# A change to a kernel

A Trainium2 kernel in Tile for eight cores. Each change is traced through the code before it is run; then its result is given, and at the end why.

## The inputs

From the reference program:

~~~python
kernel_name = 'mk_prb_d1_jaxref_r8_0222c1'
~~~

The reference program's inputs, by name, type and shape, before any split over the cores:

~~~text
L0_attn_q_input: bfloat16 [4, 512, 256]
L0_attn_Wq: bfloat16 [256, 256]
L0_attn_bq: bfloat16 [256]
L0_attn_Wk: bfloat16 [16, 256]
L0_attn_bk: bfloat16 [16]
L0_attn_Wv: bfloat16 [16, 256]
L0_attn_bv: bfloat16 [16]
L0_attn_Wo: bfloat16 [256, 256]
L0_attn_bo: bfloat16 [256]
L0_ffn_w_router: bfloat16 [256, 32]
L0_ffn_corr_bias: bfloat16 [32]
L0_ffn_gate_w: bfloat16 [32, 256, 176]
L0_ffn_up_w: bfloat16 [32, 256, 176]
L0_ffn_down_w: bfloat16 [32, 176, 256]
L0_ffn_sh_gate_w: bfloat16 [256, 352]
L0_ffn_sh_up_w: bfloat16 [256, 352]
L0_ffn_sh_down_w: bfloat16 [352, 256]
~~~

## The kernel

This version passes the check below.

~~~python
import concourse.bass as bass
import concourse.tile as tile
from concourse import mybir
from concourse.masks import make_identity
BF = mybir.dt.bfloat16
F32 = mybir.dt.float32
ALU = mybir.AluOpType
ACT = mybir.ActivationFunctionType
AX = mybir.AxisListType
T = 512
NT = 4
D = 256
E = 32
EL = 16
M = 176
NH = 8
JG = 11
JR = 2 * JG
JT = JR + 2
SAFE2 = 4900.0
ALL8 = [list(range(8))]
PE, DVE, ACTE, POOL, SP = (mybir.EngineType.PE, mybir.EngineType.DVE, mybir.EngineType.Activation, mybir.EngineType.Pool, mybir.EngineType.SP)
def input_shard_spec():
    b = ("core_a", "core_b")
    return {
        "L0_attn_q_input": (b, None, None),
        "L0_attn_Wq": ("hbm", None),
        "L0_attn_bq": ("hbm",),
        "L0_attn_Wo": (None, "hbm"),
        "L0_ffn_gate_w": ("hbm", None, None),
        "L0_ffn_up_w": ("hbm", None, None),
        "L0_ffn_down_w": ("hbm", None, None),
        "L0_ffn_sh_gate_w": (None, "hbm"),
        "L0_ffn_sh_up_w": (None, "hbm"),
        "L0_ffn_sh_down_w": ("hbm", None),
    }
def kernel(tc, ins, outs):
    nc = tc.nc
    out = outs[0]
    x_d = ins["L0_attn_q_input"]
    with (
        tc.sbuf_pool(name="const", bufs=1) as cp,
        tc.sbuf_pool(name="wts", bufs=1) as wp,
        tc.sbuf_pool(name="act", bufs=1) as ap,
        tc.sbuf_pool(name="small", bufs=1) as sp,
        tc.sbuf_pool(name="work", bufs=4) as kp,
        tc.manual_schedule(),
    ):
        x_sb = ap.tile([128, NT, D], BF, name="x_sb")
        xr = x_d[0, :, :].rearrange("(n p) d -> p n d", p=128)
        wq_sb = wp.tile([128, D], BF, name="wq_sb")
        wkv_sb = wp.tile([32, D], BF, name="wkv_sb")
        wr = wp.tile([128, 2, E], BF, name="wr")
        gw = wp.tile([128, 2, EL + 1, M], BF, name="gw")
        uw = wp.tile([128, 2, EL + 1, M], BF, name="uw")
        dw = wp.tile([128, JT, D], BF, name="dw")
        cbias = wp.tile([128, E], BF, name="cbias")
        wo_sb = wp.tile([128, 2, 128], BF, name="wo_sb")
        bo_b = wp.tile([128, D], BF, name="bo_b")
        nc.sync.dma_start(out=x_sb[:, 0:2, :], in_=xr[:, 0:2, :])
        nc.scalar.dma_start(out=x_sb[:, 2:4, :], in_=xr[:, 2:4, :])
        nc.sync.dma_start(out=wq_sb[:], in_=ins["L0_attn_Wq"][:, :])
        nc.scalar.dma_start(out=wkv_sb[0:16, :], in_=ins["L0_attn_Wk"][:, :])
        nc.gpsimd.dma_start(out=wkv_sb[16:32, :], in_=ins["L0_attn_Wv"][:, :])
        nc.scalar.preload_act_table_set("natural_log_exp_and_others")
        nc.sync.dma_start(out=gw[:, :, EL, :], in_=ins["L0_ffn_sh_gate_w"][:, :].rearrange("(p k) m -> p k m", k=2))
        nc.sync.dma_start(out=uw[:, :, EL, :], in_=ins["L0_ffn_sh_up_w"][:, :].rearrange("(p k) m -> p k m", k=2))
        bv_b = wp.tile([128, 17], BF, name="bv_b")
        nc.sync.dma_start(out=wr[:], in_=ins["L0_ffn_w_router"][:, :].rearrange("(p k) e -> p k e", k=2))
        nc.sync.dma_start(out=bv_b[:, 0:16], in_=ins["L0_attn_bv"][:].partition_broadcast(128))
        nc.sync.dma_start(out=cbias[:], in_=ins["L0_ffn_corr_bias"][:].partition_broadcast(128))
        for g in range(2):
            for w, nm in ((gw, "L0_ffn_gate_w"), (uw, "L0_ffn_up_w")):
                for k in range(2):
                    nc.sync.dma_start(out=w[:, k, g * 8 : (g + 1) * 8, :],
                                      in_=ins[nm][g * 8 : (g + 1) * 8, :, :].rearrange("e (p k) m -> k p e m", k=2)[k])
        for g in range(2):
            nc.sync.dma_start(out=dw[:, g * JG : (g + 1) * JG, :],
                              in_=ins["L0_ffn_down_w"][g * 8 : (g + 1) * 8, :, :].rearrange("e m h -> (e m) h").rearrange("(p j) h -> p j h", j=JG))
        nc.sync.dma_start(out=dw[:, JR, :], in_=ins["L0_ffn_sh_down_w"][0:128, :])
        nc.gpsimd.memset(dw[:, JR + 1, :], 0.0)
        nc.sync.dma_start(out=dw[0:48, JR + 1, :], in_=ins["L0_ffn_sh_down_w"][128:176, :])
        wqT = wp.tile([128, 2, 2, 4, 32], BF, name="wqT")
        wkT = wp.tile([128, 2, 4, 32], BF, name="wkT")
        wvT = wp.tile([128, 2, 17], BF, name="wvT")
        bq_r = wp.tile([1, 2, 4, 32], BF, name="bq_r")
        bk_r = wp.tile([1, 4, 32], BF, name="bk_r")
        ones = cp.tile([128, 128], BF, name="ones")
        eps = sp.tile([128, 1], F32, name="eps")
        nc.vector.memset(ones[:], 1.0)
        nc.vector.memset(wqT[:], 0.0)
        nc.vector.memset(bq_r[:], 0.0)
        nc.vector.memset(bk_r[:], 0.0)
        nc.vector.memset(bk_r[:, :, 16:17], 1.0)
        nc.vector.memset(bv_b[:, 16:17], 1.0)
        nc.vector.memset(eps[:], 1e-5)
        nc.vector.memset(wkT[:], 0.0)
        nc.vector.memset(wvT[:], 0.0)
        kz = ap.tile([128, 4, T], BF, name="kz")
        kf = ap.tile([128, T], BF, name="kf")
        nc.vector.memset(kz[:], 0.0)
        ident = cp.tile([128, 128], BF, name="ident")
        make_identity(nc, ident[:])
        nc.gpsimd.dma_start(out=bq_r[:, :, :, 0:16], in_=ins["L0_attn_bq"][:].rearrange("(o s j d) -> o (s j) d", o=1, s=2, j=4))
        nc.gpsimd.dma_start(out=bk_r[:, :, 0:16], in_=ins["L0_attn_bk"][:].unsqueeze(0).unsqueeze(0).broadcast_to([1, 4, 16]))
        hsel = sp.tile([128, 4], BF, name="hsel")
        nc.gpsimd.memset(hsel[:], 0.0)
        for j in range(4):
            nc.gpsimd.memset(hsel[32 * j : 32 * j + 32, j : j + 1], 1.0)
        nmask = cp.tile([128, 128], F32, name="nmask")
        nc.gpsimd.memset(nmask[:], 0.0)
        nc.gpsimd.affine_select(out=nmask[:], in_=nmask[:], pattern=[[-1, 128]], base=0, channel_multiplier=1,
                                compare_op=ALU.is_gt, fill=-1e30)
        mpad = ap.tile([128, NT, 4, 32], BF, name="mpad")
        nc.gpsimd.memset(mpad[:], 0.0)
        nc.gpsimd.dma_start(out=wo_sb[:], in_=ins["L0_attn_Wo"][:, :].rearrange("(n p) h -> p n h", p=128))
        nc.gpsimd.dma_start(out=bo_b[:], in_=ins["L0_attn_bo"][:].partition_broadcast(128))
        shw = wp.tile([128, 2, 128], BF, name="shw")
        nc.gpsimd.memset(shw[:], 0.0)
        nc.gpsimd.tensor_copy(out=shw[:, :, 0:48], in_=gw[:, :, EL, 128:176])
        nc.gpsimd.tensor_copy(out=shw[:, :, 64:112], in_=uw[:, :, EL, 128:176])
        pid = nc.gpsimd.partition_id()
        e_lo = (pid % 2) * EL
        stats = sp.tile([128, NT, 6], F32, name="stats")
        mv = sp.tile([128, NT, 2], F32, name="mv")
        rstd = sp.tile([128, NT], F32, name="rstd")
        xn = ap.tile([128, NT, D], BF, name="xn")
        xnT = ap.tile([128, 2, T], BF, name="xnT")
        xT = ap.tile([128, 2, T], BF, name="xT")
        qT = ap.tile([128, 2, T], BF, name="qT")
        sq = ap.tile([128, 3, T], BF, name="sq")
        v1 = ap.tile([128, NT, 17], BF, name="v1")
        woT = wp.tile([128, D], BF, name="woT")
        bcol = sp.tile([128, 3], F32, name="bcol")
        lgs = sp.tile([128, NT + 1, E], F32, name="lgs")
        flag = sp.tile([128, 1], mybir.dt.int32, name="flag")
        at = ap.tile([128, NT, 128], BF, name="at")
        hT = ap.tile([128, JT, T], BF, name="hT")
        nc.gpsimd.memset(hT[:, JR + 1, :], 0.0)
        cB = ap.tile([128, 2, T], BF, name="cB")
        mrow = sp.tile([128, NT, 4], F32, name="mrow")
        def square(eng, i, t):
            eng.tensor_tensor(out=sq[:, i, :], in0=t, in1=t, op=ALU.mult)
        with tc.psum_pool(name="ps_p", bufs=1) as pp:
            xn_ps = [pp.tile([128, 2, 2, 128], BF, name=f"xn_ps{m}", tag="ab"[m]) for m in range(2)]
            warm = pp.tile([128, T], F32, name="warm", tag="c")
            xt_ps = [pp.tile([128, 2, 2, 128], BF, name="xt_ps0", tag="d")]
            b_ps = pp.tile([128, 3], F32, name="b_ps", tag="e")
            q0 = [pp.tile([128, 256], F32, name="q0_ps0", tag="f")]
            xt_ps.append(pp.tile([128, 2, 2, 128], BF, name="xt_ps1", tag="g"))
            w_ps = pp.tile([128, 2, 256], BF, name="w_ps", tag="h")
            def warmup(n):
                for i in range(n):
                    nc.tensor.matmul(warm[:], lhsT=ones[:], rhs=ones[:].unsqueeze(1).broadcast_to([128, 4, 128]), start=True, stop=True)
            def xt(m):
                for n in (2 * m, 2 * m + 1):
                    for k in range(2):
                        nc.tensor.transpose(xt_ps[m][:, n % 2, k, :], x_sb[:, n, k::2], ident[:])
            def xtcopy(m):
                nc.vector.tensor_copy(
                    out=xT[:, :, m * 256 : (m + 1) * 256].rearrange("p k (n t) -> p n k t", n=2), in_=xt_ps[m][:])
            def rs(m):
                r2 = rstd[:, 2 * m : 2 * m + 2]
                nc.scalar.activation(out=r2, in_=mv[:, 2 * m : 2 * m + 2, 1], func=ACT.Ln, bias=eps[:])
                nc.scalar.activation(out=r2, in_=r2, func=ACT.Exp, scale=-0.5)
            def xnorm(m):
                for n in (2 * m, 2 * m + 1):
                    nc.vector.tensor_scalar(out=xn[:, n, :], in0=x_sb[:, n, :], scalar1=mv[:, n, 0:1], scalar2=rstd[:, n : n + 1],
                                            op0=ALU.subtract, op1=ALU.mult)
            def xnt(m):
                for n in (2 * m, 2 * m + 1):
                    for k in range(2):
                        nc.tensor.transpose(xn_ps[m][:, n % 2, k, :], xn[:, n, k::2], ident[:])
                nc.vector.tensor_copy(
                    out=xnT[:, :, m * 256 : (m + 1) * 256].rearrange("p k (n t) -> p n k t", n=2), in_=xn_ps[m][:])
            def kcopy(eng, m, t):
                o = kf[:, m * 256 : (m + 1) * 256]
                if eng is nc.scalar:
                    nc.scalar.activation(out=o, in_=t, func=ACT.Identity, bias=bcol[:, 2:3])
                else:
                    eng.tensor_scalar(out=o, in0=t, scalar1=bcol[:, 2:3], scalar2=None, op0=ALU.add)
            def kzcopy(j, lo, hi):
                p = slice(32 * j, 32 * j + 32)
                nc.vector.tensor_copy(out=kz[p, j, lo:hi], in_=kf[p, lo:hi])
            def qcopy(eng, s, lo, hi, t):
                if eng is nc.scalar:
                    nc.scalar.activation(out=qT[:, s, lo:hi], in_=t, func=ACT.Identity, scale=0.25, bias=bcol[:, s : s + 1])
                else:
                    eng.tensor_scalar(out=qT[:, s, lo:hi], in0=t, scalar1=0.25, scalar2=bcol[:, s : s + 1], op0=ALU.mult, op1=ALU.add)
            def proj(t, w, lo, hi):
                for k in range(2):
                    nc.tensor.matmul(t, lhsT=w[:, k].rearrange("p j d -> p (j d)"), rhs=xnT[:, k, lo:hi], start=(k == 0), stop=(k == 1))
            warmup(5)
            for m in range(2):
                for n in (2 * m, 2 * m + 1):
                    nc.vector.bn_stats(out=stats[:, n, :], in_=x_sb[:, n, :])
                for n in (2 * m, 2 * m + 1):
                    nc.vector.bn_aggr(out=mv[:, n, :], in_=stats[:, n, :])
            xt(0)
            rs(0)
            rs(1)
            warmup(1)
            for k in range(2):
                nc.tensor.transpose(w_ps[:, k, 0:128], wq_sb[:, k::2], ident[:])
                nc.tensor.transpose(w_ps[:, k, 128:160], wkv_sb[:, k::2], ident[0:32, 0:32])
            xt(1)
            xnorm(0)
            nc.vector.tensor_copy(out=wkT[:, :, :, 0:16], in_=w_ps[:, :, 128:144].unsqueeze(2).broadcast_to([128, 2, 4, 16]))
            nc.scalar.copy(out=wqT[:, :, :, :, 0:16].rearrange("p k s j d -> p k (s j) d"),
                           in_=w_ps[:, :, 0:128].rearrange("p k (a d) -> p k a d", d=16))
            nc.scalar.preload_act_table_set("exp_and_others")
            xnorm(1)
            warmup(1)
            xnt(0)
            for s in range(2):
                nc.tensor.matmul(b_ps[:, s : s + 1], lhsT=bq_r[:, s, :, :].rearrange("o j d -> o (j d)"), rhs=ones[0:1, 0:1], start=True, stop=True)
            nc.tensor.matmul(b_ps[:, 2:3], lhsT=bk_r[:].rearrange("o j d -> o (j d)"), rhs=ones[0:1, 0:1], start=True, stop=True)
            nc.vector.tensor_scalar(out=bcol[:, 0:2], in0=b_ps[:, 0:2], scalar1=0.25, scalar2=None, op0=ALU.mult)
            nc.vector.tensor_copy(out=bcol[:, 2:3], in_=b_ps[:, 2:3])
            xnt(1)
            k0_ps = pp.tile([128, 256], F32, name="k0_ps", tag="a")
            k1_ps = pp.tile([128, 256], F32, name="k1_ps", tag="c")
            q0.append(pp.tile([128, 256], F32, name="q0_ps1", tag="b"))
            proj(k0_ps[:], wkT, 0, 256)
            proj(q0[0][:], wqT[:, :, 0], 0, 256)
            proj(k1_ps[:], wkT, 256, T)
            proj(q0[1][:], wqT[:, :, 0], 256, T)
            qcopy(nc.scalar, 0, 0, 256, q0[0][:])
            qcopy(nc.scalar, 0, 256, T, q0[1][:])
            kcopy(nc.vector, 0, k0_ps[:])
            kzcopy(0, 0, 256)
            kzcopy(1, 0, 256)
            kcopy(nc.scalar, 1, k1_ps[:])
            nc.vector.tensor_copy(out=wvT[:, :, 0:16], in_=w_ps[:, :, 144:160])
            xtcopy(0)
            xtcopy(1)
            kzcopy(0, 256, T)
            kzcopy(1, 256, T)
            square(nc.gpsimd, 0, qT[:, 0, :])
            kzcopy(2, 0, T)
            kzcopy(3, 0, T)
        with (
            tc.psum_pool(name="ps_st", bufs=2, reuse_waits="tile") as pst,
            tc.psum_pool(name="ps_f", bufs=3, reuse_waits="tile") as pf,
            tc.psum_pool(name="ps_o", bufs=1, reuse_waits="tile") as po,
        ):
            KB = ((0,), (1, 3), (2,))
            UW = (512, 512, 256)
            qTf = qT[:].rearrange("p s t -> p (s t)")
            q1 = pf.tile([128, T], F32, name="q1_ps", tag="f")
            proj(q1[:], wqT[:, :, 1], 0, T)
            qcopy(nc.vector, 1, 0, T, q1[:])
            def logits():
                t = po.tile([128, T], F32, name="lg_ps", tag="o")
                lg = t[:, 0 : (NT + 1) * E].rearrange("p (n e) -> p n e", e=E)
                v_ps = t[:, 192 : 192 + NT * 17].rearrange("p (n d) -> p n d", d=17)
                for n in range(NT):
                    for k in range(2):
                        nc.tensor.matmul(v_ps[:, n, :], lhsT=xnT[:, k, n * 128 : (n + 1) * 128], rhs=wvT[:, k, :], start=(k == 0), stop=(k == 1))
                for k in range(2):
                    nc.tensor.matmul(lg[:, NT, :], lhsT=ones[:], rhs=wr[:, k, :], start=(k == 0), stop=(k == 1))
                for n in range(NT):
                    for k in range(2):
                        nc.tensor.matmul(lg[:, n, :], lhsT=xT[:, k, n * 128 : (n + 1) * 128], rhs=wr[:, k, :], start=(k == 0), stop=(k == 1))
                nc.vector.tensor_tensor(out=v1[:], in0=v_ps, in1=bv_b[:].unsqueeze(1).broadcast_to([128, NT, 17]), op=ALU.add)
                nc.vector.tensor_copy(out=lgs[:], in_=lg)
                square(nc.vector, 1, qT[:, 1, :])
                square(nc.vector, 2, kf[:])
            def scores(u, s, redo):
                pair, i = divmod(u, 3)
                if redo:
                    st = [pf.tile([128, T], F32, name=f"s{hh}_ps", tag="f") for hh in range(2)]
                else:
                    st = [pst.tile([128, 2, T], F32, name="st", tag="st")]
                for hh in range(2):
                    t = st[hh] if redo else st[0][:, hh, :]
                    j = (2 * pair + hh) % 4
                    c = 0
                    for sb in KB[i]:
                        w = T - 128 * sb
                        if redo:
                            nc.tensor.matmul(t[:, c : c + w], lhsT=kz[:, j, sb * 128 : (sb + 1) * 128], rhs=qTf[:, bass.ds(s * T + sb * 128, w)],
                                             start=True, stop=True, skip_group_check=True)
                        else:
                            r = slice(32 * j, 32 * j + 32)
                            nc.tensor.matmul(t[:, c : c + w], lhsT=kf[r, sb * 128 : (sb + 1) * 128], rhs=qT[r, s, sb * 128 :],
                                             start=True, stop=True, skip_group_check=True)
                        c += w
                return st
            pu = {}
            def newp(u):
                i = u % 3
                pu[u] = kp.tile([128, 2, UW[i]], BF, name=f"p{i}", tag=f"p{i}", bufs=3)
            def expo(u, st):
                w = UW[u % 3]
                if len(st) == 1:
                    nc.scalar.activation(out=pu[u][:], in_=st[0][:, :, 0:w], func=ACT.Exp)
                    return
                for hh in range(2):
                    nc.scalar.activation(out=pu[u][:, hh, :], in_=st[hh][:, 0:w], func=ACT.Exp)
            def mask(u):
                c = 0
                for sb in KB[u % 3]:
                    d = pu[u][:, :, c : c + 128]
                    nc.gpsimd.affine_select(out=d, in_=d, pattern=[[0, 2], [1, 128]], base=0, channel_multiplier=-1,
                                            compare_op=ALU.is_gt, fill=0.0)
                    c += T - 128 * sb
            def pv(h, o):
                pair, hh = divmod(h, 2)
                for n in range(NT):
                    for sb in range(n + 1):
                        p = pu[3 * pair + (0, 1, 2, 1)[sb]]
                        c = (384 if sb == 3 else 0) + (n - sb) * 128
                        nc.tensor.matmul(o[:, h % 4, n, :], lhsT=p[:, hh, c : c + 128], rhs=v1[:, sb, :], start=(sb == 0), stop=(sb == n))
            def norm(s, o):
                den = kp.tile([128, 4, NT, 1], F32, name="den")
                nc.vector.tensor_scalar(out=den[:], in0=o[:, :, :, 16:17], scalar1=1e-37, scalar2=None, op0=ALU.max)
                nc.vector.reciprocal(out=den[:], in_=den[:])
                nc.vector.tensor_tensor(out=at[:, :, bass.ds(s * 64, 64)].rearrange("p n (h d) -> p h n d", d=16), in0=o[:, :, :, 0:16],
                                        in1=den[:].broadcast_to([128, 4, NT, 16]), op=ALU.mult)
            def row_max(s):
                for n in range(NT):
                    w = (n + 1) * 128
                    nh = min(4, T // w)
                    for j in range(0, 4, nh):
                        t = po.tile([128, T], F32, name="s_ps", tag="o")
                        tv = t[:, 0 : nh * w].rearrange("p (j s) -> p j s", j=nh)
                        nc.tensor.matmul(tv, lhsT=qTf[:, bass.ds(s * T + n * 128, 128)], rhs=kz[:, j : j + nh, 0:w], start=True, stop=True)
                        nc.vector.tensor_tensor(out=tv[:, :, w - 128 : w], in0=tv[:, :, w - 128 : w],
                                                in1=nmask[:].unsqueeze(1).broadcast_to([128, nh, 128]), op=ALU.add)
                        nc.vector.tensor_reduce(out=mrow[:, n, j : j + nh], in_=tv, axis=AX.X, op=ALU.max, negate=True)
                    if n == 0:
                        nc.vector.memset(mrow[0:1, 0, :], 0.0)
                    nc.vector.tensor_copy(out=mpad[:, n, :, 16:17], in_=mrow[:, n, :].unsqueeze(2))
                t = po.tile([128, T], BF, name="mt_ps", tag="o")
                for n in range(NT):
                    nc.tensor.transpose(t[:, n * 128 : (n + 1) * 128], mpad[:, n, :, :].rearrange("p j d -> p (j d)"), ident[:])
                qs = qTf[:, bass.ds(s * T, T)]
                nc.vector.tensor_tensor(out=qs, in0=qs, in1=t[:], op=ALU.add)
            b2 = sp.tile([128, 128], BF, name="b2")
            nc.gpsimd.memset(b2[:], 0.0)
            def bound():
                qn = po.tile([128, NT, 3, 4], F32, name="qn_ps", tag="o")
                for n in range(NT):
                    for s in (0, 1):
                        nc.tensor.matmul(qn[:, n, s, :], lhsT=sq[:, s, n * 128 : (n + 1) * 128], rhs=hsel[:], start=True, stop=True)
                    nc.tensor.matmul(qn[:, n, 2, 0:1], lhsT=sq[:, 2, n * 128 : (n + 1) * 128], rhs=hsel[:, 0:1], start=True, stop=True)
                yield
                nc.vector.tensor_reduce(out=b2[:, 0:1], in_=qn[:, :, 0:2, :], axis=AX.XYZ, op=ALU.max)
                nc.vector.tensor_reduce(out=b2[:, 32:33], in_=qn[:, :, 2, 0:1], axis=AX.XY, op=ALU.max)
                yield
                br = po.tile([128, 128], F32, name="br_ps", tag="o")
                nc.tensor.matmul(br[:], lhsT=b2[:], rhs=ident[:], start=True, stop=True)
                yield
                b1 = sp.tile([128, 2], F32, name="b1")
                nc.vector.tensor_reduce(out=b1[0:33, 0:1], in_=br[0:33, :], axis=AX.X, op=ALU.max)
                nc.vector.tensor_tensor(out=b1[0:1, 1:2], in0=b1[0:1, 0:1], in1=b1[32:33, 0:1], op=ALU.mult)
                nc.vector.tensor_scalar(out=flag[0:1, :], in0=b1[0:1, 1:2], scalar1=SAFE2, scalar2=None, op0=ALU.is_le)
                yield
            r1 = sp.tile([128, NT, E], F32, name="r1")
            msk = sp.tile([128, NT, E], F32, name="msk")
            sc = sp.tile([128, NT, E], F32, name="sc")
            sfc = sp.tile([128, NT, E], F32, name="sfc")
            cmb = sp.tile([128, NT, EL], BF, name="cmb")
            def router():
                nc.gpsimd.tensor_tensor(out=r1[:], in0=lgs[:, NT, :].unsqueeze(1).broadcast_to([128, NT, E]),
                                                in1=mv[:, :, 0:1].broadcast_to([128, NT, E]), op=ALU.mult)
                nc.gpsimd.tensor_tensor(out=r1[:], in0=lgs[:, 0:NT, :], in1=r1[:], op=ALU.subtract)
                nc.gpsimd.tensor_tensor(out=r1[:], in0=r1[:], in1=rstd[:].unsqueeze(2).broadcast_to([128, NT, E]), op=ALU.mult)
                yield
                nc.scalar.activation(out=sc[:], in_=r1[:], func=ACT.Tanh, scale=0.5)
                yield
                nc.gpsimd.tensor_scalar(out=sc[:], in0=sc[:], scalar1=0.5, scalar2=0.5, op0=ALU.mult, op1=ALU.add)
                nc.gpsimd.tensor_tensor(out=sfc[:], in0=sc[:], in1=cbias[:].unsqueeze(1).broadcast_to([128, NT, E]), op=ALU.add)
                yield
                v4 = sfc[:].rearrange("p n (g a b) -> p (n g) a b", a=2, b=2)
                mx = sp.tile([128, NT * 8, 2], F32, name="mx")
                mn = sp.tile([128, NT * 8, 2], F32, name="mn")
                gs = sp.tile([128, NT * 8], F32, name="gs")
                nc.vector.tensor_tensor(out=mx[:], in0=v4[:, :, :, 0], in1=v4[:, :, :, 1], op=ALU.max)
                nc.vector.tensor_tensor(out=mn[:], in0=v4[:, :, :, 0], in1=v4[:, :, :, 1], op=ALU.min)
                nc.vector.tensor_tensor(out=mn[:], in0=mx[:], in1=mn[:], op=ALU.add)
                nc.vector.tensor_tensor(out=gs[:], in0=mx[:, :, 0], in1=mx[:, :, 1], op=ALU.add)
                nc.vector.tensor_tensor(out=mn[:, :, 0], in0=mn[:, :, 0], in1=mn[:, :, 1], op=ALU.max)
                nc.vector.tensor_tensor(out=gs[:], in0=gs[:], in1=mn[:, :, 0], op=ALU.max)
                yield
                t8 = sp.tile([128, NT, 8], F32, name="t8")
                for n in range(NT):
                    nc.vector.max(out=t8[:, n, :], in_=gs[:, n * 8 : (n + 1) * 8])
                pen = sp.tile([128, NT, 8], F32, name="pen")
                gs3 = gs[:].rearrange("p (n g) -> p n g", g=8)
                nc.vector.tensor_tensor(out=pen[:], in0=gs3, in1=t8[:, :, 3:4].broadcast_to([128, NT, 8]), op=ALU.is_lt)
                yield
                nc.vector.scalar_tensor_tensor(
                    out=msk[:].rearrange("p n (g a) -> p (n g) a", a=4),
                    in0=pen[:].rearrange("p n g -> p (n g)").unsqueeze(2).broadcast_to([128, NT * 8, 4]), scalar=-1e30,
                    in1=sfc[:].rearrange("p n (g a) -> p (n g) a", a=4), op0=ALU.mult, op1=ALU.add)
                t8b = sp.tile([128, NT, 8], F32, name="t8b")
                for n in range(NT):
                    nc.vector.max(out=t8b[:, n, :], in_=msk[:, n, :])
                nc.vector.tensor_tensor(out=msk[:], in0=msk[:], in1=t8b[:, :, 5:6].broadcast_to([128, NT, E]), op=ALU.is_ge)
                yield
            def cols(w, jt, k):
                if jt < JR:
                    g, j = divmod(jt, JG)
                    return w[:, k, g * 8 : (g + 1) * 8, :].rearrange("p e m -> p (e m)")[:, j::JG]
                return w[:, k, EL, 0:128]
            def gate_up(jt, wide=False):
                if wide:
                    st = pst.tile([128, 2, T], F32, name="st", tag="st")
                g = st[:, 0, :] if wide else pf.tile([128, T], F32, name="g_ps", tag="f")[:]
                if jt == JT - 1:
                    for k in range(2):
                        nc.tensor.matmul(g, lhsT=shw[:, k, :], rhs=xnT[:, k, :], start=(k == 0), stop=(k == 1))
                    yield
                    yield g[0:48, :], g[64:112, :]
                    return
                for k in range(2):
                    nc.tensor.matmul(g, lhsT=cols(gw, jt, k), rhs=xnT[:, k, :], start=(k == 0), stop=(k == 1))
                yield
                u = st[:, 1, :] if wide else pf.tile([128, T], F32, name="u_ps", tag="f")[:]
                for k in range(2):
                    nc.tensor.matmul(u, lhsT=cols(uw, jt, k), rhs=xnT[:, k, :], start=(k == 0), stop=(k == 1))
                yield g, u
            def early_tanh(jt, g):
                r = 128 if jt < JT - 1 else 48
                e = kp.tile([128, T], F32, name="eg", tag="eg", bufs=2)
                nc.scalar.activation(out=e[0:r, :], in_=g, func=ACT.Tanh, scale=0.5)
                return e[0:r, :]
            def early_mul(jt, e, g, u):
                r = 128 if jt < JT - 1 else 48
                nc.vector.scalar_tensor_tensor(out=e, in0=e, scalar=1.0, in1=g, op0=ALU.add, op1=ALU.mult)
                nc.vector.scalar_tensor_tensor(out=hT[0:r, jt, :], in0=e, scalar=0.5, in1=u, op0=ALU.mult, op1=ALU.mult)
            def attend(units, set_of, fill=None, redo=False):
                o = None
                for u in range(units + 2):
                    if u < units:
                        st = scores(u, set_of(u), redo)
                        newp(u)
                        expo(u, st)
                        mask(u)
                    if fill:
                        fill(u)
                    if u >= 4 and u % 3 == 1:
                        pair = (u - 4) // 3
                        if pair % 2 == 0:
                            o = po.tile([128, 4, NT, 17], F32, name="o_ps", tag="o")
                        for h in (2 * pair, 2 * pair + 1):
                            pv(h, o)
                        if pair % 2:
                            norm(set_of(3 * pair), o)
            gens, rt, bd = {}, router(), bound()
            def gate(jt):
                gens[jt] = gate_up(jt)
                next(gens[jt])
            def up_pe(jt):
                gens[jt] = next(gens[jt])
            def up_tanh(jt):
                g, u = gens[jt]
                gens[jt] = early_tanh(jt, g), g, u
            def up_mul(jt):
                early_mul(jt, *gens[jt])
            def up(jt):
                up_pe(jt)
                up_tanh(jt)
                up_mul(jt)
            ahead = {}
            def rows_pe(jt):
                gen = gate_up(jt, wide=jt % 3 != 2)
                next(gen)
                ahead[jt] = next(gen)
            def rows_post(jt):
                g, u = ahead.pop(jt)
                sg = kp.tile([128, T], BF, name="sg")
                nc.scalar.activation(out=sg[:], in_=g, func=ACT.Silu)
                nc.vector.tensor_tensor(out=hT[:, jt, :], in0=u, in1=sg[:], op=ALU.mult)
            STEPS = {
                0: (logits, lambda: next(rt),),
                1: (lambda: gate(JR),),
                2: (lambda: up_pe(JR), lambda: next(bd), lambda: next(bd), lambda: up_tanh(JR), lambda: next(rt)),
                3: (lambda: next(bd), lambda: next(bd), lambda: up_mul(JR), lambda: gate(JR + 1), lambda: up(JR + 1), lambda: next(rt)),
                5: (lambda: gate(0), lambda: next(rt)),
                6: (lambda: up(0),),
                8: (lambda: gate(1), lambda: next(rt)),
                10: (lambda: next(rt),),
                9: (lambda: up(1),),
                11: (lambda: nc.scalar.preload_act_table_set("silu_and_others"),),
                12: (lambda: rows_pe(2), lambda: rows_pe(3)),
                13: (lambda: rows_post(2),),
            }
            def fill(u):
                for step in STEPS.get(u, ()):
                    step()
            attend(12, lambda u: u // 6, fill)
            rows_pe(4)
            safe = nc.values_load(flag[0:1, 0:1], engines=(PE, DVE, ACTE, POOL, SP), min_val=0, max_val=1)
            with tc.If(safe < 1, preferred_fallthrough_block=False):
                with tc.For_i(0, 2) as s:
                    row_max(s)
                    attend(6, lambda u: s, redo=True)
                nc.scalar.preload_act_table_set("silu_and_others")
            xb = ap.tile([128, NT, D], F32, name="xb")
            cx = sp.tile([128, NT, EL, 16], BF, name="cx")
            nc.gpsimd.tensor_tensor(out=cmb[:], in0=msk[:, :, bass.ds(e_lo, EL)], in1=sc[:, :, bass.ds(e_lo, EL)], op=ALU.mult)
            nc.gpsimd.tensor_copy(out=cx[:], in_=cmb[:].unsqueeze(3).broadcast_to([128, NT, EL, 16]))
            for n in range(NT):
                nc.gpsimd.tensor_tensor(out=xb[:, n, :], in0=x_sb[:, n, :], in1=bo_b[:], op=ALU.add)
            atT = ap.tile([128, NT, 128], BF, name="atT")
            fin = ap.tile([128, NT, 4, D], BF, name="fin")
            out_r = out[:, :, :].rearrange("b (n p) d -> n p b d", p=128)
            def weigh(j0, j1, n):
                ts = slice(n * 128, (n + 1) * 128)
                nc.vector.tensor_tensor(out=hT[:, j0:j1, ts], in0=hT[:, j0:j1, ts],
                                        in1=cB[:, j0 // JG, ts].unsqueeze(1).broadcast_to([128, j1 - j0, 128]), op=ALU.mult)
            WEIGH = {15: (0, 6), 16: (6, JG), 18: (JG, 17), 20: (17, 19), 21: (19, 22)}
            for jt in range(3, JR):
                if jt not in ahead:
                    rows_pe(jt)
                rows_post(jt)
                if jt == 5:
                    t = po.tile([128, D], BF, name="tpo", tag="o")
                    for k in range(2):
                        nc.tensor.transpose(t[:, k * 128 : (k + 1) * 128], wo_sb[:, k, :], ident[:])
                    nc.scalar.copy(out=woT[:], in_=t[:])
                if jt in (9, 10):
                    t = po.tile([128, T], BF, name="cb_ps", tag="o")
                    for n in range(NT):
                        nc.tensor.transpose(t[:, n * 128 : (n + 1) * 128],
                                            cx[:, n, (jt - 9) * 8 : (jt - 8) * 8, :].rearrange("p e r -> p (e r)"), ident[:])
                    nc.scalar.copy(out=cB[:, jt - 9, :], in_=t[:])
                if jt == 6:
                    t = po.tile([128, T], BF, name="at_ps", tag="o")
                    for n in range(NT):
                        nc.tensor.transpose(t[:, n * 128 : (n + 1) * 128], at[:, n, :], ident[:])
                    nc.scalar.copy(out=atT[:].rearrange("p n t -> p (n t)"), in_=t[:])
                if jt in WEIGH:
                    weigh(*WEIGH[jt], 0)
            CH = ((0, 0, D), (1, 0, D), (2, 0, D), (3, 0, 160), (3, 160, 96))
            every = [ap.tile([128, 8, w], BF, name=f"every{i}") for i, (_, _, w) in enumerate(CH)]
            with tc.collective(replica_groups=ALL8, shared_outs=[e[:] for e in every], sems=len(CH)) as cc:
                def finish(i):
                    n, c, w = CH[i]
                    cc.wait_inc(cc.sems[i], 16, acquire=[every[i][:]])
                    ev = every[i][:].rearrange("p (b two) d -> p b two d", two=2)
                    for h, q in ((1, nc.scalar), (0, nc.sync)):
                        b = slice(2 * h, 2 * h + 2)
                        nc.vector.tensor_tensor(out=fin[:, n, b, c : c + w], in0=ev[:, b, 0, :], in1=ev[:, b, 1, :], op=ALU.add)
                        if c + w == D:
                            q.dma_start(out=out_r[n][:, b, :], in_=fin[:, n, b, :])
                for i, (n, c, w) in enumerate(CH):
                    ts = slice(n * 128, (n + 1) * 128)
                    cs = slice(c, c + w)
                    y = pf.tile([128, w], F32, name="y_ps", tag="f")
                    nc.tensor.matmul(y[:], lhsT=atT[:, n, :], rhs=woT[:, cs], start=True, stop=False)
                    for m, jt in enumerate((JR, JR + 1, *range(JR))):
                        nc.tensor.matmul(y[:], lhsT=hT[:, jt, ts], rhs=dw[:, jt, cs], start=False, stop=(m == JT - 1))
                    if i < 2:
                        for m in ((1,), (2, 3))[i]:
                            weigh(0, JG, m)
                            weigh(JG, JR, m)
                    po_sb = ap.tile([128, w], BF, name=f"po_sb{i}")
                    nc.vector.scalar_tensor_tensor(out=po_sb[:], in0=xb[:, n, cs], scalar=0.5, in1=y[:], op0=ALU.mult, op1=ALU.add)
                    cc.remote_dma_broadcast_einops(every[i][:], po_sb[:], remote_sem=cc.sems[i], repeat="R p f -> S p R f")
                    if i in (1, 2):
                        finish(i - 1)
                for i in range(2, len(CH)):
                    finish(i)
~~~

## The check

Each version is built for the chip and then run in the instruction-level simulator with its race detector on. The run must end, and the outputs must be finite and agree with the reference within bounds. A version can fail by a data race, a semaphore race, a deadlock, NaN or inf, wrong values, a read of memory that it has not written, or a refusal by the build. The simulator fills memory that was never written with NaN and refuses most reads of bytes that still belong to an earlier tile. Tile gives a tile its slot at its first write; tiles of one tag take their slots in the order in which the code first writes them, while other ready work may be reordered; a deadlock over slots is found when the kernel is built. The race detector takes semaphore waits and drains, with what follows from them, as order. Queue order serves between TensorE's matmuls and transposes, except in the row-tile case below; on another engine it does not order a compute instruction's write after an earlier compute instruction's read, whatever the distance. It also counts as data races, when nothing orders them, two engines on one PSUM bank and 32-partition quadrant, reads included; two matmuls from different row tiles of one tiling mode into one bank and quadrant; and two Pool instructions in which different Q7 cores both read or both write the same 16 partitions, the cores being counted from each operand's start partition. A wait on an engine's compute instruction covers its earlier compute instructions. Most reads of SBUF or PSUM bytes last written under another tensor's name are refused, padding included.

## Change 1, to the kernel above

~~~diff
--- before.py
+++ after.py
@@ -98,7 +98,6 @@
         nc.vector.memset(wvT[:], 0.0)
         kz = ap.tile([128, 4, T], BF, name="kz")
         kf = ap.tile([128, T], BF, name="kf")
-        nc.vector.memset(kz[:], 0.0)
         ident = cp.tile([128, 128], BF, name="ident")
         make_identity(nc, ident[:])
         nc.gpsimd.dma_start(out=bq_r[:, :, :, 0:16], in_=ins["L0_attn_bq"][:].rearrange("(o s j d) -> o (s j) d", o=1, s=2, j=4))
@@ -146,7 +145,7 @@
             warm = pp.tile([128, T], F32, name="warm", tag="c")
             xt_ps = [pp.tile([128, 2, 2, 128], BF, name="xt_ps0", tag="d")]
             b_ps = pp.tile([128, 3], F32, name="b_ps", tag="e")
-            q0 = [pp.tile([128, 256], F32, name="q0_ps0", tag="f")]
+            q0 = [None, pp.tile([128, 256], F32, name="q0_ps1", tag="f")]
             xt_ps.append(pp.tile([128, 2, 2, 128], BF, name="xt_ps1", tag="g"))
             w_ps = pp.tile([128, 2, 256], BF, name="w_ps", tag="h")
             def warmup(n):
@@ -179,9 +178,6 @@
                     nc.scalar.activation(out=o, in_=t, func=ACT.Identity, bias=bcol[:, 2:3])
                 else:
                     eng.tensor_scalar(out=o, in0=t, scalar1=bcol[:, 2:3], scalar2=None, op0=ALU.add)
-            def kzcopy(j, lo, hi):
-                p = slice(32 * j, 32 * j + 32)
-                nc.vector.tensor_copy(out=kz[p, j, lo:hi], in_=kf[p, lo:hi])
             def qcopy(eng, s, lo, hi, t):
                 if eng is nc.scalar:
                     nc.scalar.activation(out=qT[:, s, lo:hi], in_=t, func=ACT.Identity, scale=0.25, bias=bcol[:, s : s + 1])
@@ -220,7 +216,7 @@
             xnt(1)
             k0_ps = pp.tile([128, 256], F32, name="k0_ps", tag="a")
             k1_ps = pp.tile([128, 256], F32, name="k1_ps", tag="c")
-            q0.append(pp.tile([128, 256], F32, name="q0_ps1", tag="b"))
+            q0[0] = pp.tile([128, 256], F32, name="q0_ps0", tag="e")
             proj(k0_ps[:], wkT, 0, 256)
             proj(q0[0][:], wqT[:, :, 0], 0, 256)
             proj(k1_ps[:], wkT, 256, T)
@@ -228,17 +224,11 @@
             qcopy(nc.scalar, 0, 0, 256, q0[0][:])
             qcopy(nc.scalar, 0, 256, T, q0[1][:])
             kcopy(nc.vector, 0, k0_ps[:])
-            kzcopy(0, 0, 256)
-            kzcopy(1, 0, 256)
-            kcopy(nc.scalar, 1, k1_ps[:])
+            kcopy(nc.vector, 1, k1_ps[:])
             nc.vector.tensor_copy(out=wvT[:, :, 0:16], in_=w_ps[:, :, 144:160])
             xtcopy(0)
             xtcopy(1)
-            kzcopy(0, 256, T)
-            kzcopy(1, 256, T)
             square(nc.gpsimd, 0, qT[:, 0, :])
-            kzcopy(2, 0, T)
-            kzcopy(3, 0, T)
         with (
             tc.psum_pool(name="ps_st", bufs=2, reuse_waits="tile") as pst,
             tc.psum_pool(name="ps_f", bufs=3, reuse_waits="tile") as pf,
@@ -248,8 +238,6 @@
             UW = (512, 512, 256)
             qTf = qT[:].rearrange("p s t -> p (s t)")
             q1 = pf.tile([128, T], F32, name="q1_ps", tag="f")
-            proj(q1[:], wqT[:, :, 1], 0, T)
-            qcopy(nc.vector, 1, 0, T, q1[:])
             def logits():
                 t = po.tile([128, T], F32, name="lg_ps", tag="o")
                 lg = t[:, 0 : (NT + 1) * E].rearrange("p (n e) -> p n e", e=E)
@@ -266,6 +254,18 @@
                 nc.vector.tensor_copy(out=lgs[:], in_=lg)
                 square(nc.vector, 1, qT[:, 1, :])
                 square(nc.vector, 2, kf[:])
+            def first():
+                st = pst.tile([128, 2, T], F32, name="st", tag="st")
+                newp(0)
+                for lo, hi in ((0, 256), (256, T)):
+                    for hh in range(2):
+                        r = slice(32 * hh, 32 * hh + 32)
+                        nc.tensor.matmul(st[:, hh, lo:hi], lhsT=kf[r, 0:128], rhs=qT[r, 0, lo:hi], start=True, stop=True, skip_group_check=True)
+                    nc.scalar.activation(out=pu[0][:, :, lo:hi], in_=st[:, :, lo:hi], func=ACT.Exp)
+                    if lo == 0:
+                        proj(q1[:], wqT[:, :, 1], 0, T)
+                        qcopy(nc.vector, 1, 0, T, q1[:])
+                mask(0)
             def scores(u, s, redo):
                 pair, i = divmod(u, 3)
                 if redo:
@@ -434,7 +434,9 @@
             def attend(units, set_of, fill=None, redo=False):
                 o = None
                 for u in range(units + 2):
-                    if u < units:
+                    if u == 0 and not redo:
+                        first()
+                    elif u < units:
                         st = scores(u, set_of(u), redo)
                         newp(u)
                         expo(u, st)
@@ -475,26 +477,32 @@
                 nc.scalar.activation(out=sg[:], in_=g, func=ACT.Silu)
                 nc.vector.tensor_tensor(out=hT[:, jt, :], in0=u, in1=sg[:], op=ALU.mult)
             STEPS = {
-                0: (logits, lambda: next(rt),),
+                0: (logits, lambda: next(rt)),
                 1: (lambda: gate(JR),),
-                2: (lambda: up_pe(JR), lambda: next(bd), lambda: next(bd), lambda: up_tanh(JR), lambda: next(rt)),
-                3: (lambda: next(bd), lambda: next(bd), lambda: up_mul(JR), lambda: gate(JR + 1), lambda: up(JR + 1), lambda: next(rt)),
-                5: (lambda: gate(0), lambda: next(rt)),
-                6: (lambda: up(0),),
-                8: (lambda: gate(1), lambda: next(rt)),
-                10: (lambda: next(rt),),
-                9: (lambda: up(1),),
+                2: (lambda: up(JR), lambda: next(bd), lambda: next(bd), lambda: next(rt)),
+                3: (lambda: next(bd), lambda: next(bd), lambda: gate(JR + 1), lambda: up(JR + 1), lambda: next(rt), lambda: gate(0)),
+                4: (lambda: up(0),),
+                5: (lambda: gate(1), lambda: next(rt)),
+                6: (lambda: up(1),),
+                7: (lambda: gate(2),),
+                8: (lambda: up(2), lambda: next(rt)),
+                9: (lambda: gate(3),),
+                10: (lambda: up(3), lambda: next(rt),),
                 11: (lambda: nc.scalar.preload_act_table_set("silu_and_others"),),
-                12: (lambda: rows_pe(2), lambda: rows_pe(3)),
-                13: (lambda: rows_post(2),),
+                12: (lambda: rows_pe(4), lambda: rows_pe(6)),
+                13: (lambda: rows_post(4),),
             }
             def fill(u):
                 for step in STEPS.get(u, ()):
                     step()
             attend(12, lambda u: u // 6, fill)
-            rows_pe(4)
+            rows_pe(5)
             safe = nc.values_load(flag[0:1, 0:1], engines=(PE, DVE, ACTE, POOL, SP), min_val=0, max_val=1)
             with tc.If(safe < 1, preferred_fallthrough_block=False):
+                nc.vector.memset(kz[:], 0.0)
+                for j in range(4):
+                    r = slice(32 * j, 32 * j + 32)
+                    nc.vector.tensor_copy(out=kz[r, j, :], in_=kf[r, :])
                 with tc.For_i(0, 2) as s:
                     row_max(s)
                     attend(6, lambda u: s, redo=True)
@@ -513,7 +521,7 @@
                 nc.vector.tensor_tensor(out=hT[:, j0:j1, ts], in0=hT[:, j0:j1, ts],
                                         in1=cB[:, j0 // JG, ts].unsqueeze(1).broadcast_to([128, j1 - j0, 128]), op=ALU.mult)
             WEIGH = {15: (0, 6), 16: (6, JG), 18: (JG, 17), 20: (17, 19), 21: (19, 22)}
-            for jt in range(3, JR):
+            for jt in range(5, JR):
                 if jt not in ahead:
                     rows_pe(jt)
                 rows_post(jt)
~~~

### Trace

1. Hunks in order.
   - The early `kz` memset goes.
   - `q0[1]` takes PSUM tag "f", and `q0[0]` later takes tag "e" behind `b_ps`. Tag "b" keeps only `xn_ps1`.
   - `kzcopy` and its six calls go, and the second `kcopy` moves from ScalarE to VectorE.
   - `proj(q1)` and its copy move into a new `first()`, which does unit 0 in two halves of 256 columns in one `st` tile.
   - `attend` calls `first()` for u = 0 outside redo.
   - `STEPS` is reshuffled: rows 2 and 3 use the early tanh path, rows 4 and 6 go ahead at step 12, and row 5 after `attend`.
   - `kz` is built inside the `If`, and the row loop starts at 5.

2. Are the new PSUM tags safe? `b_ps` in "e" is read by the two VectorE writes of `bcol`, both printed before `proj(q0[0][:], ...)`, the first write of the new tile in "e". The slot therefore passes on after those reads. `q0_ps1` is alone in "f". There are still eight tags of one bank each, and 256 fp32 columns are 1 KiB, inside a bank. The biases in `bcol` are written before `qcopy` and `kcopy` read them.

3. Who reads `kz` now? `row_max` and `scores` with `redo` true, both inside the `If`. There, `nc.vector.memset(kz[:], 0.0)` and four copies from `kf[r, :]` precede the loop. The copies have equal input and output partitions (0, 32, 64, 96), 512 columns each, and `kf` is complete by then. The memset and copies overlap on VectorE, where queue order alone would not do, but Tile tracks the write-after-write and adds the waits. `mrow` is likewise created outside the branch and first written within it. No reader stands outside the branch.

4. `first()`, first half: hh = 0 uses rows 0..31 into `st[:, 0, 0:256]`, and hh = 1 uses rows 32..63 into `st[:, 1, 0:256]`. An `st` tile is 2 × 512 fp32, so hh picks the bank. Two row tiles never share a bank, and the second half repeats that split. `q1` goes to its own `pf` bank.

5. Second half: can the matmul into `st[:, 0, 256:512]` collide with the `Exp` still reading `st[:, :, 0:256]`? It is the same bank and quadrants, on TensorE against ScalarE. The Trainium skill, page "PSUM — Partial Sum Buffer", says different addresses in one bank and quadrant still collide, so disjoint columns are no defence. The order comes from Tile, which serialises any same-bank pair of two engines within one tensor. `st` is one tensor, so the second pair waits for the first `Exp`. `start=True` clears written bits over the bank but not data, and nothing accumulates there.

6. Values of unit 0: `UW[0]` is 512, the two halves fill `pu[0][:, :, 0:512]`, and `mask(0)` handles columns 0..127 after both. The products match the old `scores(0)`: sb = 0, heads j = 0 and 1, set 0. `qT[:, 1, :]` is written inside `first()`, before `logits` squares it and before unit 6 reads it.

7. Generator counts. `router` has six yields; `next(rt)` stands at steps 0, 2, 3, 5, 8, 10, which is six. `bound` has four; two calls at step 2 and two at step 3. `up(jt)` performs `up_pe`, `up_tanh`, `up_mul`, each after its `gate`. Rows 0 to 3 give 0.5·(tanh(g/2)+1)·g·u, which is silu(g)·u. Row 4 ends at step 13, and the loop finishes 5 to 21. Special cases at 5, 6, 9, 10 and from 15 on remain in range. Step 10 tanh precedes the step 11 silu preload.

8. Slots of `pf` (three): q1, gJR, uJR, gJR+1, g0, u0, g1, u1, g2, u2, g3, u3. At each new write at most two older tiles are live and their consumers are already printed, for example u2 after the step 4 readers of g0. The `eg` tag has two buffers and each tile is consumed at once. `pst`: row 4 follows unit 10, row 6 follows unit 11, and row 7 follows row 4, finished at step 13.

9. What is live across the `If`? Row 6 is wide (6 % 3 = 0) and holds one `pst` slot. Row 5 is narrow (5 % 3 = 2), so `rows_pe(5)` holds two of the three `pf` slots until `rows_post(5)`, after the branch. Before the change rows 3 and 4 crossed it, both wide, leaving `pf` empty. In redo, `scores` asks for two `pf` tiles, `s0_ps` and `s1_ps`, with one slot left. Does that close a cycle?

10. Run redo unit 0: matmuls of hh = 0 write `s0_ps` in the free slot. Those of hh = 1 need a slot for `s1_ps`. Its only source inside the branch is the release of `s0_ps`, whose last reader is `nc.scalar.activation(out=pu[u][:, hh, :], in_=st[hh][:, 0:w], ...)` for hh = 0. That `Exp` is printed after the hh = 1 matmul, but needs only the hh = 0 matmuls and the `pu` slot. ScalarE has nothing ahead of it that waits on `s1_ps`. The chain is matmul s0, Exp s0, matmul s1, Exp s1: acyclic on one slot.

11. This needs the builder to schedule the first `Exp` while the hh = 1 matmul is held, and to take slots from a free pool instead of strict rotation. Other ready work may be reordered and allocation is from a free pool, which supports it. What `tc.manual_schedule()` imposes is not printed, and the Trainium skill does not say. Strict textual order would make this a slot deadlock at build, whether or not the branch is taken. Middle unit 3 and last unit 5 repeat the same chain, and `row_max` and `o_ps` use only `po`.

12. Neighbours: `kcopy` on VectorE reads one PSUM input with pointer scalar `bcol`, which is legal. The removed copies carried no waits written by hand. Collective code is untouched, and the rows it reads from `hT` are all written.

13. Weighing: no race, wrong value or unwritten read was found. The riskiest new access is the half-bank matmul of step 5, closed by Tile's same-bank serialisation on `st`. The leading doubt is the single remaining `pf` slot in the redo branch. The dependences are acyclic, so a pass is forecast, with a build-time slot deadlock as the main alternative.

Verdict before the run: it passes the check (chance of passing: 60 in 100).

### Result

The version deadlocked.

~~~text
concourse.bass_interp.DeadlockException: Deadlock detected!
Tile s0_ps_728 (needed by I-655, BassTileConditionalBlock from kernel.py::501) is waiting for a slot of tag 'f' of pool 'ps_f' (bufs=3); only 2 of that tag's slots are held (by g_ps_635, u_ps_638), but this control-flow block can't start until as many are free as its body uses.
If the tiles on a line above must be live at the same time, raise bufs= for their tag or give some of them another tag.
Core 0, ins I-830, InstTensorTensor from kernel.py::512 deadlocked waiting for instruction I-655, BassTileConditionalBlock from kernel.py::501 to start in instruction I-830
Core 0, ins I-831, InstTensorCopy from kernel.py::513 deadlocked waiting for instruction I-830, InstTensorTensor from kernel.py::512 to complete in instruction I-831
Core 0, ins I-832, InstTensorTensor from kernel.py::515 deadlocked waiting for instruction I-831, InstTensorCopy from kernel.py::513 to start in instruction I-832
Core 0, ins I-833, InstTensorTensor from kernel.py::515 deadlocked waiting for instruction I-832, InstTensorTensor from kernel.py::515 to start in instruction I-833
Core 0, ins I-834, InstTensorTensor from kernel.py::515 deadlocked waiting for instruction I-833, InstTensorTensor from kernel.py::515 to start in instruction I-834
Core 0, ins I-839, InstActivation from kernel.py::477 deadlocked waiting for instruction I-655, BassTileConditionalBlock from kernel.py::501 to start in instruction I-839
Core 0, ins I-840, InstTensorTensor from kernel.py::478 deadlocked waiting for instruction I-839, InstActivation from kernel.py::477 to complete in instruction I-840
Core 0, ins I-840, InstTensorTensor from kernel.py::478 deadlocked waiting for instruction I-655, BassTileConditionalBlock from kernel.py::501 to start in instruction I-840
Core 0, ins I-842, InstMatmult from kernels/kernel.
~~~

## Trying a fix

Steps 9 to 11 of the trace found the place: row 5 is narrow, so its g_ps_635 and u_ps_638 hold two of the three slots of tag 'f' across the If, block I-655 at line 501, while s0_ps_728 needs slots there. Step 11's doubt decides: the block cannot start until all the slots its body uses are free. The readers, I-839 and I-840, wait for that block. A repair must let no 'f' tile cross it.

~~~diff
--- before.py
+++ after.py
@@ -497,5 +497,5 @@
                     step()
             attend(12, lambda u: u // 6, fill)
-            rows_pe(5)
+            rows_pe(7)
             safe = nc.values_load(flag[0:1, 0:1], engines=(PE, DVE, ACTE, POOL, SP), min_val=0, max_val=1)
             with tc.If(safe < 1, preferred_fallthrough_block=False):
~~~

Row 7 is wide (7 % 3 = 1). It takes the ps_st slot that rows_post(4) frees, while row 6 holds the other. The redo branch uses no 'st' tile, and tag 'f' is empty when the block starts. The loop then computes row 5 itself and finds rows 6 and 7 in ahead; the next wide tile, row 9, follows rows_post(6). The remaining risk is a fault hidden behind the deadlock, such as kz first written in the branch or the new order of first(). Chance of passing: 84 in 100.

The patched version passed the check.

The patch cures the fault in the check; it was not run on a chip. "A repair must let no 'f' tile cross it" says more than the runs show: no run tried one held 'f' tile. "Step 11's doubt decides" is not right either: that doubt was about textual order, and what decides is the block's claim at its start. Nor does the pass show that the redo branch was executed. Row 5's matmuls no longer go ahead of the branch, row 7's do; the rest of the change stays. Finishing row 5 before the `If`, at step 13, would also leave no 'f' tile held there.

## Why change 1 failed

The deciding rule is in the message: the block "can't start until as many are free as its body uses". The exact number demanded is not printed, but one free slot was too few. In the passing kernel the branch uses the same 'f' tiles; there rows 3 and 4 crossed the `If`, both wide, in `pst` slots that redo never uses, and narrow row 2 was finished at step 13.

On a chip. The build stops while the instructions are being ordered, so no program exists and nothing reaches a chip.

The trace in hindsight. Step 9 found the right place. Steps 10 and 11 then closed it wrongly. Step 10 let `s0_ps` and `s1_ps` take turns in one slot ("acyclic on one slot"), looking only at the instructions inside the body and leaving out that the block can't start until as many slots are free as its body uses. That the body uses two tiles of the tag per unit was visible in `st = [pf.tile(...) for hh in range(2)]`, and a `tc.If` is scheduled as one discrete unit, so nothing outside can be interleaved to free a slot.

Step 11 tied a build deadlock to strict textual order, and step 13 kept it only as the alternative; the reported cause is the block's up-front claim instead. The patched version passes with no 'f' tile held at the block, which agrees with that.

Step 8's clause that the consumers of the live older tiles are already printed is false for `g2`, which `up_tanh` and `up_mul` read only after `up_pe` has written `u2`. This does no harm: `u2` needs only the release of `g1` or `u1`, both read at step 6.

When a change moves work across a `tc.If`, list every tile live over the block by pool and tag, and check, for each tag whose tiles in the body are all first written there, that as many slots are free as the body uses tiles, at most `bufs`, since by the message the block cannot start with fewer. Here, for a row computed by `rows_pe`, its number modulo 3 decides which pool it occupies.
